# A change to a kernel

A Trainium2 kernel in Tile. Each change is traced through the code before it is run; then its result is given, and at the end why.

## The reference

~~~python
import numpy as np
import jax
import jax.numpy as jnp
def _softmax(x, axis=-1):
    return jax.nn.softmax(x, axis=axis)
def _gelu(x):
    return jax.nn.gelu(x, approximate=True)
def _silu(x):
    return jax.nn.silu(x)
def _sigmoid(x):
    return jax.nn.sigmoid(x)
def _layernorm(x, axis=-1, eps=1e-05):
    m = jnp.mean(x, axis=axis, keepdims=True)
    v = jnp.var(x, axis=axis, keepdims=True)
    return (x - m) / jnp.sqrt(v + eps)
def _scatter_add(tgt, idx, src, axis=0):
    return tgt.at[idx].add(src)
def _segment_sum(src, seg, n):
    return jax.ops.segment_sum(src, seg, n)
kernel_name = 'mk_prb_d1_jaxref_r4_628b53'
def setup_inputs(seed: int=0):
    np.random.seed(seed)
    _w = jnp.asarray
    def _L0_attn_setup():
        import jax, jax.numpy as jnp
        import numpy as np
        import math
        E = 512
        H = 16
        D = E // H
        def _alibi_slopes(n):
            def pow2_slopes(n):
                start = 2 ** (-2 ** (-(math.log2(n) - 3)))
                return [start * start ** i for i in range(n)]
            if math.log2(n).is_integer():
                return pow2_slopes(n)
            c = 2 ** math.floor(math.log2(n))
            return pow2_slopes(c) + _alibi_slopes(2 * c)[::2][:n - c]
        def _alibi_bias(seq_len):
            slopes = jnp.asarray(_alibi_slopes(H), dtype=jnp.float32)
            pos = jnp.arange(seq_len)
            rel = jnp.abs(pos[None, :] - pos[:, None]).astype(jnp.float32)
            return -slopes[:, None, None] * rel[None, :, :]
        key = jax.random.key(seed)
        ks = jax.random.split(key, 5)
        B, S = (2, 512)
        scale = 1.0 / math.sqrt(E)
        x = jax.random.normal(ks[0], (B, S, E), dtype=jnp.float32)
        Wq = jax.random.normal(ks[1], (E, E), dtype=jnp.float32) * scale
        Wk = jax.random.normal(ks[2], (E, E), dtype=jnp.float32) * scale
        Wv = jax.random.normal(ks[3], (E, E), dtype=jnp.float32) * scale
        Wo = jax.random.normal(ks[4], (E, E), dtype=jnp.float32) * scale
        z = jnp.zeros((E,), dtype=jnp.float32)
        return {'x': x, 'Wq': Wq, 'bq': z, 'Wk': Wk, 'bk': z, 'Wv': Wv, 'bv': z, 'Wo': Wo, 'bo': z}
    _L0_attn_in = _L0_attn_setup()
    def _L0_ffn_setup():
        import jax, jax.numpy as jnp
        import numpy as np
        TOP_K = 2
        key = jax.random.key(seed)
        k1, k2, k3, k4 = jax.random.split(key, 4)
        B, S, H, I, E = (2, 256, 512, 352, 8)
        hidden_states = jax.random.normal(k1, (B, S, H), dtype=jnp.float32)
        gate_w = jax.random.normal(k2, (E, H), dtype=jnp.float32) * (1.0 / np.sqrt(H))
        w1 = jax.random.normal(k3, (E, 2 * I, H), dtype=jnp.float32) * (1.0 / np.sqrt(H))
        w2 = jax.random.normal(k4, (E, H, I), dtype=jnp.float32) * (1.0 / np.sqrt(I))
        return {'hidden_states': hidden_states, 'gate_w': gate_w, 'w1': w1, 'w2': w2}
    _L0_ffn_in = _L0_ffn_setup()
    _d = {'L0_attn_x': _L0_attn_in['x'], 'L0_attn_Wq': _L0_attn_in['Wq'], 'L0_attn_bq': _L0_attn_in['bq'], 'L0_attn_Wk': _L0_attn_in['Wk'], 'L0_attn_bk': _L0_attn_in['bk'], 'L0_attn_Wv': _L0_attn_in['Wv'], 'L0_attn_bv': _L0_attn_in['bv'], 'L0_attn_Wo': _L0_attn_in['Wo'], 'L0_attn_bo': _L0_attn_in['bo'], 'L0_ffn_gate_w': _L0_ffn_in['gate_w'], 'L0_ffn_w1': _L0_ffn_in['w1'], 'L0_ffn_w2': _L0_ffn_in['w2']}
    _x0 = _d['L0_attn_x']
    _d['L0_attn_x'] = jax.random.normal(jax.random.fold_in(jax.random.key(seed), 1), (4, 1024, 512), dtype=_x0.dtype)
    del _x0
    return _d
def reference(L0_attn_x, L0_attn_Wq, L0_attn_bq, L0_attn_Wk, L0_attn_bk, L0_attn_Wv, L0_attn_bv, L0_attn_Wo, L0_attn_bo, L0_ffn_gate_w, L0_ffn_w1, L0_ffn_w2):
    def _L0_attn_ref(x, Wq, bq, Wk, bk, Wv, bv, Wo, bo):
        import jax, jax.numpy as jnp
        import numpy as np
        import math
        E = 512
        H = 16
        D = E // H
        def _alibi_slopes(n):
            def pow2_slopes(n):
                start = 2 ** (-2 ** (-(math.log2(n) - 3)))
                return [start * start ** i for i in range(n)]
            if math.log2(n).is_integer():
                return pow2_slopes(n)
            c = 2 ** math.floor(math.log2(n))
            return pow2_slopes(c) + _alibi_slopes(2 * c)[::2][:n - c]
        def _alibi_bias(seq_len):
            slopes = jnp.asarray(_alibi_slopes(H), dtype=jnp.float32)
            pos = jnp.arange(seq_len)
            rel = jnp.abs(pos[None, :] - pos[:, None]).astype(jnp.float32)
            return -slopes[:, None, None] * rel[None, :, :]
        B, S, _ = x.shape
        def proj(W, b):
            return (x @ W.T + b).reshape(B, S, H, D).transpose(0, 2, 1, 3)
        q = proj(Wq, bq)
        k = proj(Wk, bk)
        v = proj(Wv, bv)
        scores = jnp.einsum('bhqd,bhkd->bhqk', q, k) / math.sqrt(D)
        causal = jnp.triu(jnp.ones((S, S), dtype=bool), k=1)
        scores = jnp.where(causal[None, None], -jnp.inf, scores)
        scores = scores + _alibi_bias(S)[None]
        probs = jax.nn.softmax(scores, axis=-1)
        out = jnp.einsum('bhqk,bhkd->bhqd', probs, v)
        out = out.transpose(0, 2, 1, 3).reshape(B, S, E)
        return out @ Wo.T + bo
    def _L0_ffn_ref(hidden_states, gate_w, w1, w2):
        import jax, jax.numpy as jnp
        import numpy as np
        TOP_K = 2
        B, S, H = hidden_states.shape
        E = gate_w.shape[0]
        T = B * S
        x = hidden_states.reshape(T, H)
        logits = jnp.einsum('th,eh->te', x, gate_w)
        probs = jax.nn.softmax(logits, axis=-1)
        topw, sel = jax.lax.top_k(probs, TOP_K)
        topw = topw / jnp.sum(topw, axis=-1, keepdims=True)
        combine = jnp.zeros((T, E), dtype=x.dtype).at[jnp.arange(T)[:, None], sel].add(topw)
        gate_up = jnp.einsum('th,eoh->eto', x, w1)
        g, u = jnp.split(gate_up, 2, axis=-1)
        act = jax.nn.silu(g) * u
        expert_out = jnp.einsum('eti,ehi->eth', act, w2)
        out = jnp.einsum('eth,te->th', expert_out, combine)
        return out.reshape(B, S, H)
    x = L0_attn_x
    xn = _layernorm(x, axis=-1)
    x = x + _L0_attn_ref(xn, L0_attn_Wq, L0_attn_bq, L0_attn_Wk, L0_attn_bk, L0_attn_Wv, L0_attn_bv, L0_attn_Wo, L0_attn_bo) + _L0_ffn_ref(xn, L0_ffn_gate_w, L0_ffn_w1, L0_ffn_w2)
    return x
_drawn_inputs = setup_inputs
def setup_inputs(seed=0):
    import zlib
    import numpy as np
    out = dict(_drawn_inputs(seed))
    spreads = {'L0_attn_bq': (0.0, 0.389),
     'L0_attn_bk': (0.0, 0.8),
     'L0_attn_bv': (0.0, 0.1),
     'L0_attn_bo': (0.0, 0.1)}
    factors = {}
    for name, (base, spread) in spreads.items():
        noise = np.random.default_rng([zlib.crc32(name.encode()), seed]).standard_normal(out[name].shape)
        drawn = base * np.exp(spread * noise) if base else spread * noise
        out[name] = jnp.asarray(drawn.astype(out[name].dtype))
    for name, factor in factors.items():
        out[name] = (out[name] * factor).astype(out[name].dtype)
    return out
~~~

## The kernel

This version passes the check below. Parts that the changes do not touch are left out, as marked.

~~~python
import math
from contextlib import ExitStack
import concourse.bass as bass
import concourse.tile as tile
from concourse import mybir
from concourse.masks import make_identity
from concourse._compat import with_exitstack
F32 = mybir.dt.float32
BF16 = mybir.dt.bfloat16
U32 = mybir.dt.uint32
AF = mybir.ActivationFunctionType
ALU = mybir.AluOpType
PSUM = bass.MemoryType.PSUM
P = 128
EPS = 1e-5
MASKED = 1e30
HUGE = 3e38
def alibi_slopes(n):
    start = 2 ** (-(2 ** (-(math.log2(n) - 3))))
    return [start * start**i for i in range(n)]
@with_exitstack
def kernel_body(
# ... lines 23 to 38 left out
):
    nc = tc.nc
    T, E = x.shape
    S = T // B
    H = 16
    D = E // H
    HC = P // D
    NC = E // P
    NT = T // P
    ST = S // P
    QB = 512
    NQ = S // QB
    QT = QB // P
    NE = gateT.shape[1]
    FI = w2T.shape[1]
    slopes = alibi_slopes(H)
    const = ctx.enter_context(tc.tile_pool(name="const", bufs=1))
    dram = ctx.enter_context(tc.tile_pool(name="dram", bufs=1, space=bass.MemoryType.DRAM))
    LG = 4
    xn_d = [dram.tile([P, NC, LG * P], F32, name=f"xn_d{g}") for g in range(NT // LG)]
    xr_d = dram.tile([T, E], F32, name="xr_d")
    o_d = [dram.tile([P, NC, QB], F32, name=f"o_d{g}") for g in range(NT // QT)]
    ident = const.tile([P, P], F32, tag="ident", name="ident")
    identb = const.tile([P, P], BF16, tag="identb", name="identb")
    TOP = 2
    BLK = P
    NBLK = (T * TOP - NE) // BLK + NE
    ys_d = dram.tile([NBLK * BLK, E], F32, name="ys_d")
    slot = const.tile([P, TOP, NT], U32, tag="slot", name="slot")
    share = const.tile([P, NT, TOP], F32, tag="share", name="share")
    token = const.tile([P, NBLK], U32, tag="token", name="token")
    eid = const.tile([P, NBLK], U32, tag="eid", name="eid")
    ident = const.tile([P, P], F32, tag="ident", name="ident")
    identb = const.tile([P, P], BF16, tag="identb", name="identb")
    eps = const.tile([P, 1], F32, tag="eps", name="eps")
# ... lines 74 to 76 left out
    bq_sb = const.tile([P, NC], F32, tag="bq", name="bq_sb")
    bk_sb = const.tile([P, NC], F32, tag="bk", name="bk_sb")
    bv_sb = const.tile([P, NC], F32, tag="bv", name="bv_sb")
    bo_sb = const.tile([P, E], F32, tag="bo", name="bo_sb")
    def load_consts():
        nc.sync.dma_start(bq_sb, bq.rearrange("(c p) -> p c", p=P))
        nc.sync.dma_start(bk_sb, bk.rearrange("(c p) -> p c", p=P))
        nc.sync.dma_start(bv_sb, bv.rearrange("(c p) -> p c", p=P))
        nc.sync.dma_start(bo_sb, bo.partition_broadcast(P))
    qscale = const.tile([P, NC], F32, tag="qscale", name="qscale")
    def set_qscale():
        for h in range(H):
            p0 = (h % HC) * D
            nc.gpsimd.memset(
                qscale[p0 : p0 + D, h // HC : h // HC + 1], -1.0 / (math.sqrt(D) * slopes[h])
            )
    with ExitStack() as actx:
        wp = actx.enter_context(tc.tile_pool(name="wp", bufs=1))
        qkv = actx.enter_context(tc.tile_pool(name="qkv", bufs=1))
        sp = actx.enter_context(tc.tile_pool(name="sp", bufs=2))
        hctx = ExitStack()
        banks = {
            "ring": hctx.enter_context(tc.tile_pool(name="ps_h", bufs=7, space=PSUM)),
            "routing": hctx.enter_context(tc.tile_pool(name="ps_r", bufs=1, space=PSUM)),
        }
        def bank(shape, dtype, name):
            return banks["ring"].tile(shape, dtype, tag="s", name=name)
        INV = 3 + P // D
        NK = ST
        def set_attention():
            rel = wp.tile([P, S], F32, tag="rel", name="rel")
# ... lines 108 to 123 left out
            place = wp.tile([P, NK], F32, tag="place", name="place")
# ... lines 125 to 131 left out
            slope_sb = wp.tile([P, H], F32, tag="slope", name="slope_sb")
            kbias = wp.tile([P, H, NK], F32, tag="kbias", name="kbias")
# ... lines 134 to 136 left out
            qplace = wp.tile([P, QT, HC], F32, tag="qplace", name="qplace")
# ... lines 138 to 144 left out
            quarter = wp.tile([P, P], BF16, tag="quarter", name="quarter")
            nc.gpsimd.memset(quarter, 1.0)
            ones_b = wp.tile([P, P], BF16, tag="ones_b", name="ones_b")
# ... lines 148 to 161 left out
            pick_inv = wp.tile([P, P], BF16, tag="pick_inv", name="pick_inv")
# ... lines 163 to 167 left out
            for k in range(2):
                t3 = wp.tile([P, QT, HC, D], BF16, tag=f"terms{k}", name=f"terms{k}")
# ... lines 170 to 174 left out
        wv_sb = wp.tile([P, NC, E], F32, tag="wv", name="wv_sb")
        wo_sb = wp.tile([P, NC, E], F32, tag="wo", name="wo_sb")
        def load_wv():
            nc.sync.dma_start(wv_sb, wvT.rearrange("(i p) o -> p i o", p=P))
        def load_wo():
            nc.sync.dma_start(wo_sb, woT.rearrange("(i p) o -> p i o", p=P))
        every_row = wp.tile([P, NC, P], F32, tag="bv_rows", name="bv_rows")
        def project_bias():
            ps = bank([P, E], F32, name="pbv")
            for c in range(NC):
                nc.tensor.matmul(
                    ps,
                    lhsT=every_row[:, c, :],
                    rhs=wo_sb[:, c, :],
                    start=(c == 0),
                    stop=(c == NC - 1),
                )
            return ps
# ... lines 193 to 195 left out
        ln = lctx.enter_context(tc.tile_pool(name="ln", bufs=2))
        def once(name, shape, dtype=F32):
            return ln.tile(shape, dtype, tag=name, name=name, bufs=1)
        def after_norm(name, shape, dtype=F32):
            return ln.tile(shape, dtype, tag="xg", name=name, bufs=XG)
        gate_sb = once("gate", [P, NC, D])
        nc.gpsimd.memset(gate_sb, 0.0)
        def load_gate():
            nc.sync.dma_start(gate_sb[:, :, :NE], gateT.rearrange("(c p) n -> p c n", p=P))
        top = once("top", [P, NT, 8])
        idx = once("idx", [P, NT, 8], U32)
        chunk_sum = once("chunk_sum", [P, NE])
        nc.gpsimd.tensor_tensor(chunk_sum, ident[:, 0:NE], ident[:, D : D + NE], ALU.add)
        for c in range(2, NC):
            nc.gpsimd.tensor_tensor(chunk_sum, chunk_sum, ident[:, c * D : c * D + NE], ALU.add)
        pairs, rows, xTs, lgTs, mvs, rstds = {}, {}, {}, {}, {}, {}
        NP = NT // 2
        XG, XZ = 5, 6
        def pair_rows(d, p):
            return d[2 * p * P : 2 * (p + 1) * P, :].rearrange("(n p) e -> p n e", p=P)
        def load_pair(p, split=()):
            if XG <= p < XG + XZ:
                t = sp.tile([P, S], F32, tag="z", name=f"xz{p}", bufs=XZ)
                t = t.rearrange("p (n e) -> p n e", n=2)
            else:
                t = ln.tile([P, 2, E], F32, tag="xg", name=f"xg{p}", bufs=XG)
            pairs[p] = t
            if split:
                for n, eng in enumerate(split):
                    r0 = (2 * p + n) * P
                    eng.dma_start(t[:, n, :], x[r0 : r0 + P, :])
            else:
                nc.sync.dma_start(t, pair_rows(x, p))
        def xt(t):
            return pairs[t // 2][:, t % 2, :]
        def norm_stats(g):
            mv = ln.tile([P, LG, 2], F32, tag="mv", name=f"mv{g}")
            for n in range(LG):
                stats = ln.tile([P, 6], F32, tag="stats", name=f"stats{g}_{n}")
                nc.vector.bn_stats(stats, xt(g * LG + n))
                nc.vector.bn_aggr(mv[:, n, :], stats)
            rstd = ln.tile([P, LG, 1], F32, tag="rstd", name=f"rstd{g}")
            mvs[g], rstds[g] = mv, rstd
        def norm_root(g):
            nc.scalar.activation(rstds[g], mvs[g][:, :, 1:2], AF.Sqrt, bias=eps)
        def norm_rows(g):
            mv, rstd = mvs.pop(g), rstds.pop(g)
            nc.vector.reciprocal(rstd, rstd)
            shift = ln.tile([P, 1], F32, tag="shift", name=f"shift{g}")
            nc.vector.scalar_tensor_tensor(
                shift, mv[:, 1, 0:1], -1.0, rstd[:, 1, :], ALU.mult, ALU.mult
            )
            for n in range(LG):
                t = xt(g * LG + n)
                if n == 1:
                    nc.scalar.activation(t, t, AF.Identity, bias=shift, scale=rstd[:, n, :])
                    continue
                eng = nc.vector if n == 0 else nc.gpsimd
                eng.tensor_scalar(
                    t, t, mv[:, n, 0:1], rstd[:, n, :], ALU.subtract, ALU.mult
                )
        def norm_first():
            mv = ln.tile([P, LG, 2], F32, tag="mv", name="mv0")
            rstd = ln.tile([P, LG, 1], F32, tag="rstd", name="rstd0")
            def stats_(n):
                stats = ln.tile([P, 6], F32, tag="stats", name=f"stats0_{n}")
                nc.vector.bn_stats(stats, xt(n))
                nc.vector.bn_aggr(mv[:, n, :], stats)
                nc.scalar.activation(rstd[:, n, :], mv[:, n, 1:2], AF.Sqrt, bias=eps)
            def rows(n):
                r, m = rstd[:, n, :], mv[:, n, 0:1]
                nc.vector.reciprocal(r, r)
                if n % 2 == 0:
                    nc.vector.tensor_scalar(xt(n), xt(n), m, r, ALU.subtract, ALU.mult)
                    return
                shift = ln.tile([P, 1], F32, tag="shift", name=f"shift0_{n}")
                nc.vector.scalar_tensor_tensor(shift, m, -1.0, r, ALU.mult, ALU.mult)
                nc.scalar.activation(xt(n), xt(n), AF.Identity, bias=shift, scale=r)
# ... lines 274 to 278 left out
        def norm_turn(g):
            b, s = g // NQ, g % NQ
            if b == 0:
                xT = qkv.tile([P, NC, QB], F32, tag="xnT", name=f"xnT_{b}_{s}", bufs=2)
                xnT[b, s] = xT
            else:
                xT = ln.tile([P, NC, QB], F32, tag="xT", name=f"xT{g}", bufs=2)
            xTs[g] = xT
            for n in range(LG):
                t = g * LG + n
                ptr = bank([P, NC, P], F32, name=f"ptr{t}")
                for c in range(NC):
                    nc.tensor.transpose(ptr[:, c, :], xt(t)[:, c * P : (c + 1) * P], ident)
                nc.scalar.copy(xT[:, :, n * P : (n + 1) * P], ptr)
            for p in range(g * LG // 2, (g + 1) * LG // 2):
                nc.sync.dma_start(pair_rows(xr_d, p), pairs.pop(p))
            for p in range(g * LG // 2, (g + 1) * LG // 2):
                if XG + XZ + p < NP and p < XG:
                    load_pair(XG + XZ + p)
        def norm_gate(g):
            xT = xTs.pop(g)
            plg = bank([P, LG * P], F32, name=f"plg{g}")
            for c in range(NC):
                nc.tensor.matmul(
                    plg[c * D : (c + 1) * D, :],
                    lhsT=gate_sb[:, c, :],
                    rhs=xT[:, c, :],
                    start=True,
                    stop=True,
                    skip_group_check=True,
                )
            if g >= NQ:
                nc.scalar.dma_start(xn_d[g], xT)
            lgT = ln.tile([P, LG * P], F32, tag="lgT", name=f"lgT{g}", bufs=1)
            nc.scalar.copy(lgT, plg)
            lgTs[g] = lgT
        def norm_top(g):
# ... lines 316 to 325 left out
            logits = ln.tile([P, LG, NE], F32, tag="logits", name=f"logits{g}")
# ... lines 327 to 331 left out
        NB = T // BLK
        def set_route():
            def ramp(name, n, step=1, channel=0):
                t = once(name, [P, n])
                nc.gpsimd.iota(
                    t,
                    pattern=[[step, n]],
                    base=0,
                    channel_multiplier=channel,
                    allow_small_or_imprecise_dtypes=True,
                )
                return t
# ... lines 344 to 360 left out
        psum = banks["routing"].tile([P, QB], F32, tag="o", name="routing")
        COLS = NBLK
# ... lines 363 to 368 left out
        def norm_pick(g):
            ts = slice(g * LG, (g + 1) * LG)
            idf = ln.tile([P, LG, TOP], F32, tag="idf", name=f"idf{g}")
# ... lines 372 to 384 left out
        def norm_rank(g):
            ts = slice(g * LG, (g + 1) * LG)
            for w, of in ((before, picked), (every, ahead_)):
                nc.tensor.matmul(
                    p_rank[:, ts, :].rearrange("p t e -> p (t e)"),
                    lhsT=w,
                    rhs=of[:, ts, :].rearrange("p t e -> p (t e)"),
                    start=(w is before),
                    stop=(w is every),
                    skip_group_check=True,
                )
        def count_pairs():
            nc.tensor.matmul(
                p_count, lhsT=every, rhs=ahead_[:, NT, :], start=True, stop=True, skip_group_check=True
            )
        def route():
            def prefix(src, n, name):
                d, k = 1, 0
                while d < n:
                    dst = once(f"{name}{k % 2}", list(src.shape))
                    nc.vector.tensor_copy(dst[..., :d], src[..., :d])
                    nc.vector.tensor_tensor(dst[..., d:], src[..., d:], src[..., : n - d], ALU.add)
                    src, d, k = dst, 2 * d, k + 1
                return src
# ... lines 409 to 414 left out
            )
            blocks = once("blocks", [P, NE])
            nc.vector.tensor_reduce(blocks, more, mybir.AxisListType.X, ALU.add)
            ends = prefix(blocks, NE, "ends")
            first = once("first", [P, NE])
            nc.vector.tensor_tensor(first, ends, blocks, ALU.subtract)
            nc.vector.tensor_scalar(first, first, float(BLK), None, ALU.mult)
            rank = once("rank", [P, NT, NE])
            nc.vector.tensor_tensor(
                rank, p_rank, first.unsqueeze(1).to_broadcast([P, NT, NE]), ALU.add
            )
            slotf = once("slotf", [P, TOP, NT])
            for j in range(TOP):
                nc.vector.tensor_tensor(picks[j], picks[j], rank, ALU.mult)
                nc.vector.tensor_reduce(slotf[:, j, :], picks[j], mybir.AxisListType.X, ALU.add)
            nc.vector.tensor_copy(slot, slotf)
            bnum = once("bnum", [P, NBLK])
            over = after_norm("over", [P, NBLK, NE])
            nc.vector.tensor_tensor(
# ... lines 434 to 438 left out
            nc.vector.tensor_reduce(bnum, over, mybir.AxisListType.X, ALU.add)
            nc.vector.tensor_scalar(eid, bnum, float(NE - 1), None, ALU.min)
            part = once("part", [P, 2, TOP, NT], U32)
            nc.vector.tensor_scalar(part[:, 0], slot, 7, None, ALU.logical_shift_right)
            nc.vector.tensor_scalar(part[:, 1], slot, P - 1, None, ALU.bitwise_and)
            partf = once("partf", [P, 2, TOP, NT])
            nc.vector.tensor_copy(partf, part)
            yield
            CH = 8
            made = []
            def fill_table():
                t0, place_, both = made.pop(0)
                for k in range(TOP * CH):
                    nc.tensor.matmul(
                        ptab,
                        lhsT=place_[:, k // CH, k % CH, :],
                        rhs=both[:, k // CH, k % CH].rearrange("p v c -> p (v c)"),
                        start=(t0 == 0 and k == 0),
                        stop=(t0 + CH == NT and k == TOP * CH - 1),
                        skip_group_check=True,
                    )
            for t0 in range(0, NT, CH):
# ... lines 461 to 468 left out
                both = ln.tile([P, TOP, CH, 2, COLS], BF16, tag="xT", name=f"both{t0}", bufs=2)
                nc.scalar.activation(both[:, :, :, 0, :], col, AF.Identity, scale=iota_col)
                if t0 < NT // 2:
                    for t in range(CH):
                        nc.scalar.activation(
# ... lines 474 to 481 left out
                )
                if t0 >= NT // 2:
                    nc.vector.tensor_tensor(
                        both[:, :, :, 1, :],
# ... lines 486 to 493 left out
            fill_table()
            table = once("table", [P, 2, COLS])
            nc.vector.tensor_copy(table.rearrange("p v c -> p (v c)"), ptab)
            nc.vector.scalar_tensor_tensor(
                token, table[:, 1, :], float(P), table[:, 0, :], ALU.mult, ALU.add
            )
            ex = once("ex", [P, NT, 1])
            nc.vector.tensor_tensor(ex, top[:, :, 1:2], top[:, :, 0:1], ALU.subtract)
            nc.scalar.activation(ex, ex, AF.Exp)
            nc.vector.tensor_scalar(share[:, :, 0:1], ex, 1.0, None, ALU.add)
            nc.vector.reciprocal(share[:, :, 0:1], share[:, :, 0:1])
            nc.vector.tensor_tensor(share[:, :, 1:2], share[:, :, 0:1], ex, ALU.mult)
        def load_x(b):
            for s in range(NQ):
                t = qkv.tile([P, NC, QB], F32, tag="xnT", name=f"xnT_{b}_{s}", bufs=2)
                nc.sync.dma_start(t, xn_d[b * NQ + s])
                xnT[b, s] = t
        wqks = {}
        def load_wqk(name, b, c):
            if (name, b, c) in wqks:
                return
            t = wp.tile([P, NC, P], F32, tag="wqk", name=f"w{name}_{b}_{c}", bufs=3)
            w = (wqT if name == "q" else wkT)[:, c * P : (c + 1) * P]
            nc.sync.dma_start(t, w.rearrange("(i p) o -> p i o", p=P))
            wqks[name, b, c] = t
        def qk_pieces(b, c):
            if c == 0 and b > 0:
                load_x(b)
            for name in "qk":
                load_wqk(name, b, c)
            ws = {name: wqks.pop((name, b, c)) for name in "qk"}
            def piece(which, s):
                ps = bank([P, QB], F32, name=f"p{which}_{b}_{c}_{s}")
# ... lines 527 to 534 left out
                dst = qkv.tile([P, QB], F32, tag=which, name=f"{which}_{b}_{c}_{s}", bufs=5)
                if which == "q" and c < 2 and b == 0:
                    nc.scalar.activation(
                        dst,
# ... lines 539 to 544 left out
                elif which == "q":
# ... lines 546 to 548 left out
                    qs[b, c, s] = dst
                else:
                    nc.scalar.activation(dst, ps, AF.Identity, bias=bk_sb[:, c : c + 1])
                    ks[b, c, s] = dst
            return [lambda w=w, s=s: piece(w, s) for s in range(NQ) for w in "qk"]
        def v_pieces(b):
            def piece(t):
# ... lines 556 to 564 left out
                v = qkv.tile([P, E], F32, tag="v", name=f"v_{b}_{t}", bufs=12)
                if b == 0:
                    nc.scalar.copy(v, ps)
                else:
                    nc.vector.tensor_copy(v, ps)
                vs[b, t] = v
            return [lambda t=t: piece(t) for t in range(ST)]
        FCH = [(f, min(P, FI - f)) for f in range(0, FI, P)]
        NF = len(FCH)
        w1r = w1T.rearrange("n (c p) f -> n p c f", p=P)
        def expert_pieces():
            es, w1s, w2s, rows, xsT, acts, actT = {}, {}, {}, {}, {}, {}, {}
            def load_w1(k):
                if k == NBLK:
                    return
                es[k] = nc.sync.value_load(eid[0:1, k : k + 1], min_val=0, max_val=NE - 1)
                for c in range(NC):
                    w = phase["ex"].tile([P, 2, FI], F32, tag="w1", name=f"w1_{k}_{c}", bufs=6)
                    nc.sync.dma_start(
                        w.rearrange("p g f -> p (g f)"),
                        w1r[bass.ds(es[k], 1), :, c, :].rearrange("o p f -> p (o f)"),
                    )
                    w1s[k, c] = w
            def load_w2(k):
                if k == NBLK:
                    return
                for f, (f0, m) in enumerate(FCH):
                    w = phase["ex"].tile([P, E], F32, tag="w2", name=f"w2_{k}_{f}", bufs=4)
                    nc.sync.dma_start(
                        w[:m, :],
                        w2T[bass.ds(es[k], 1), f0 : f0 + m, :].rearrange("o p e -> p (o e)"),
                    )
                    w2s[k, f] = w
            def load_rows(k):
                if k >= NBLK:
                    return
                r = phase["ex"].tile([P, E], F32, tag="xs", name=f"xs_{k}", bufs=3)
                nc.gpsimd.indirect_dma_start(
                    out=r[:, :],
                    out_offset=None,
                    in_=xr_d[:, :],
                    in_offset=bass.IndirectOffsetOnAxis(ap=token[:, k : k + 1], axis=0),
                )
                rows[k] = r
            def turn(k):
                if k == NBLK:
                    return
                xsT[k] = phase["ex"].tile([P, NC, P], F32, tag="xsT", name=f"xsT_{k}", bufs=2)
                ps = bank([P, NC, P], F32, name=f"pxs_{k}")
                r = rows.pop(k)
                for c in range(NC):
                    nc.tensor.transpose(ps[:, c, :], r[:, c * P : (c + 1) * P], ident)
                nc.vector.tensor_copy(xsT[k], ps)
            def half_up(k, gu):
                ps = bank([P, FI], F32, name=f"p{('gate', 'up')[gu]}_{k}")
                for c in range(NC):
                    nc.tensor.matmul(
                        ps,
                        lhsT=xsT[k][:, c, :],
                        rhs=w1s[k, c][:, gu, :],
                        start=(c == 0),
                        stop=(c == NC - 1),
                    )
                return ps
            def gate(k):
                turn_act(k - 1)
                if k == NBLK:
                    return
                ps = half_up(k, 0)
                th = phase["ex"].tile([P, FI], F32, tag="th", name=f"th_{k}", bufs=2)
                nc.scalar.activation(th, ps, AF.Tanh, scale=0.5)
                nc.vector.scalar_tensor_tensor(th, th, 1.0, ps, ALU.add, ALU.mult)
                acts[k] = th
            def up(k):
                ps = half_up(k, 1)
                th = acts[k]
                acts[k] = phase["ex"].tile([P, FI], F32, tag="act", name=f"act_{k}", bufs=2)
                nc.vector.scalar_tensor_tensor(acts[k], th, 0.5, ps, ALU.mult, ALU.mult)
                load_w1(k + 1)
                turn(k + 1)
            def turn_act(k):
# ... lines 646 to 651 left out
                actT[k] = phase["ex"].tile([P, NF, P], F32, tag="actT", name=f"actT_{k}", bufs=2)
# ... lines 653 to 657 left out
            def down(k):
# ... lines 659 to 670 left out
                r = phase["ex"].tile([P, E], F32, tag="ye", name=f"yr_{k}", bufs=2)
# ... lines 672 to 674 left out
            def begin():
                load_w1(0)
                load_w2(0)
                for k in range(3):
                    load_rows(k)
            def second_layer(k):
                down(k - 1)
                load_rows(k + 3)
# ... lines 683 to 689 left out
        def s_width(g):
            s, j = S_GROUPS[g]
            return QB - max(j * P - s * QB, 0)
        def final_pieces(b):
            held = {}
            def load(i, xr=None, o=None):
                t = b * ST + i
                if xr is None:
                    xr = phase["fin"].tile(
# ... lines 699 to 705 left out
                if b < B - 1:
                    if o is None:
                        o = phase["fin"].tile([P, NC, P], F32, tag="ot", name=f"ot{t}", bufs=4)
# ... lines 709 to 711 left out
            def gather(i):
                t = b * ST + i
                for j in range(TOP):
                    g = phase["fin"].tile([P, E], F32, tag="g", name=f"g{t}_{j}", bufs=8)
                    nc.gpsimd.indirect_dma_start(
                        out=g[:, :],
                        out_offset=None,
                        in_=ys_d[:, :],
                        in_offset=bass.IndirectOffsetOnAxis(ap=slot[:, j, t : t + 1], axis=0),
                    )
                    held[i] += (g,)
            def project(t, xr, lhsTs):
                y = bank([P, E], F32, name=f"y{t}")
                for c in range(NC):
                    nc.tensor.matmul(
                        y, lhsT=lhsTs[c], rhs=wo_sb[:, c, :], start=(c == 0), stop=(c == NC - 1)
                    )
                nc.vector.tensor_tensor(xr, y, xr, ALU.add)
            def store(t, xr):
                nc.sync.dma_start(out[t * P : (t + 1) * P, :], xr)
            def piece(i):
                xr, o = held[i][:2]
                if o is not None:
                    project(b * ST + i, xr, [o[:, c, :] for c in range(NC)])
            def join(i):
                t = b * ST + i
                xr, o, *gs = held[i]
                for j in range(TOP):
                    nc.vector.scalar_tensor_tensor(
                        xr, gs[j], share[:, t, j : j + 1], xr, ALU.mult, ALU.add
                    )
                if o is not None:
                    store(t, xr)
            def rest(i):
                t = b * ST + i
                cols = slice((i % QT) * P, (i % QT + 1) * P)
                project(t, held[i][0], [oTs[b, c, i // QT][:, cols] for c in range(NC)])
                store(t, held[i][0])
            return load, gather, piece, join, rest, held
        M_GROUPS = []
        for tiles in [(QT - 1,)] + [(i, ST - 2 - i) for i in range(QT, ST - 1)] + [(ST - 1,)]:
            L = (tiles[0] + 1) * P
# ... lines 754 to 757 left out
        assert all(sum(n for _, _, n, _ in parts) == QB for parts in M_GROUPS)
        S_GROUPS = [(s, j) for s in range(NQ) for j in range((s + 1) * QT)]
# ... lines 760 to 763 left out
        def largest(b, c, g):
# ... lines 765 to 779 left out
            if parts[0][1] == 0:
                for h in range(HC):
                    zs[h] = sp.tile([P, S], F32, tag="z", name=f"z_{b}_{c}_{g}_{h}", bufs=6)
            ends = []
            for i, k0, n, col in parts:
                s = i // QT
                if s not in leasts:
                    leasts[s] = (
                        sp.tile([P, NQ, QT, HC], F32, tag="least", name=f"l_{b}_{c}_{s}"),
                        sp.tile([P, QT, HC], F32, tag="total", name=f"total_{b}_{c}_{s}"),
# ... lines 790 to 792 left out
                L = (i + 1) * P
# ... lines 794 to 805 left out
                if k0 + n == L:
                    top = sp.tile([P, HC], F32, tag="top", name=f"top_{b}_{c}_{i}", bufs=4)
# ... lines 808 to 814 left out
            z = dict(zs)
            def sums(h, i, L, z0, top, total):
                nc.scalar.activation(
                    z[h][:, z0 : z0 + L],
                    z[h][:, z0 : z0 + L],
                    AF.Exp,
                    bias=top[:, h : h + 1],
                    scale=-slopes[c * HC + h],
                    accum_out=total[:, i % QT, h : h + 1],
                )
# ... lines 825 to 834 left out
        def run_sums(share=1):
            for _ in range(len(late_sums) // share):
                late_sums.pop(0)()
        def run_later():
            for e in list(later):
                e[0] -= 1
                if e[0] == 0:
                    later.remove(e)
                    e[1]()
        def finish_largest(b, c, s):
            lt, total = leasts.pop(s)
            f = sp.tile([P, QT, HC, 2], F32, tag="f", name=f"f_{b}_{c}_{s}")
            nc.vector.tensor_tensor(f[:, :, :, 0], qplace, lt[:, s], ALU.subtract)
            nc.vector.reciprocal(f[:, :, :, 1], total)
            for k in range(3):
                term = terms[s % 2][:, :, :, k : k + INV + 1 : INV]
                nc.vector.tensor_copy(term, f)
                if k < 2:
                    nc.vector.tensor_tensor(f, f, term, ALU.subtract)
        def turn_largest(b, c, s):
            t3 = terms[s % 2]
            pt = bank([P, QT, P], BF16, name=f"pt_{b}_{c}_{s}")
            for i in range(QT):
                nc.tensor.transpose(
                    pt[:, i, :], t3[:, i].rearrange("p h d -> p (h d)"), identb
                )
            mT = sp.tile([P, QT, P], BF16, tag="mT", name=f"mT_{b}_{c}_{s}", bufs=3)
            nc.vector.tensor_copy(mT, pt)
            mTs[b, c, s] = mT.rearrange("p i q -> p (i q)")
        probs = {}
        def scores(b, c, g):
# ... lines 866 to 899 left out
            for h in range(HC):
                hh = c * HC + h
                pr = sp.tile([P, QB], F32, tag="pr", name=f"pr_{b}_{c}_{g}_{h}", bufs=8)
# ... lines 903 to 923 left out
        def spread_inverse(b, c, s):
            ps = bank([P, QB], F32, name=f"pi_{b}_{c}_{s}")
            nc.tensor.matmul(ps, lhsT=pick_inv, rhs=mTs[b, c, s], start=True, stop=True)
            inv = sp.tile([P, QB], F32, tag="inv", name=f"inv_{b}_{c}_{s}", bufs=1)
            nc.vector.tensor_copy(inv, ps)
            invs[b, c, s] = inv
        def last_group(g):
            s, j = S_GROUPS[g]
            return j == (s + 1) * QT - 1
        def values(b, c, gs):
            s, j0 = S_GROUPS[gs[0]]
            q0 = max(j0 * P - s * QB, 0)
            o = bank([P, QB], F32, name=f"o_{b}_{c}_{gs[0]}")
            for k, g in enumerate(gs):
                j = S_GROUPS[g][1]
                q1 = max(j * P - s * QB, 0)
                prs = probs.pop((b, c, g))
                for h in range(HC):
                    col = c * P + h * D
                    nc.tensor.matmul(
# ... lines 944 to 946 left out
                        start=(k == 0),
                        stop=(k == len(gs) - 1),
                        skip_group_check=True,
                    )
            if j0 == 0:
                oTs[b, c, s] = sp.tile(
# ... lines 953 to 958 left out
            def divide():
                nc.vector.tensor_tensor(oT, oT, invs.pop((b, c, s)), ALU.mult)
                if b < B - 1:
                    nc.sync.dma_start(o_d[b * NQ + s][:, c, :], oT)
            if last_group(gs[-1]):
                later.append([1, divide])
        NG = len(S_GROUPS)
        assert NG >= len(M_GROUPS)
        actx.enter_context(tc.manual_schedule(engines=None))
        def route_pieces():
            stages = route()
            return [lambda: next(stages, None) for _ in range(1 + NT // 8 + 1)]
        def final_all():
            ops = [final_pieces(b) for b in range(B)]
            order = [(ops[b], i) for b in range(B - 1) for i in range(ST)]
            for i in range(ST):
                order.insert(i * B + B - 1, (ops[B - 1], i))
            ahead = 3
            def prime():
                o = qkv.tile([P, NC, QB], F32, tag="xnT", name="ot_first", bufs=2)
                xr = wp.tile([P, NC, E], F32, tag="wv", name="xr_first")
                for n, (op, i) in enumerate(order[:ahead]):
                    op[0](i, xr[:, n, :], o[:, :, n * P : (n + 1) * P])
            waiting = list(range(len(order)))
            def gathered(upto):
                while waiting and waiting[0] <= upto:
                    op, i = order[waiting[0]]
                    if i not in op[5]:
                        return
                    waiting.pop(0)
                    op[1](i)
            def begin():
                gathered(ahead - 1)
            res = [prime, lambda: order[0][0][2](order[0][1]), begin]
            for k, (op, i) in enumerate(order):
                def one(k=k, op=op, i=i):
                    if k + ahead < len(order):
                        nxt, ni = order[k + ahead]
                        nxt[0](ni)
                    if k > 0:
                        op[2](i)
                    if k == 0:
                        gathered(ahead)
                    joins = range(2 * (k - ahead), min(2 * (k - ahead) + 2, k + 1)) if k < 2 * ahead else [k]
                    for m in joins:
                        if m >= 0:
                            order[m][0][3](order[m][1])
                            gathered(m + ahead + 1)
                    if k + 1 == len(order):
                        assert not waiting
                res.append(one)
            return res, ops[B - 1][4]
        phase = {}
        def begin_experts():
            lctx.close()
            phase["ctx"] = ExitStack()
            phase["ex"] = phase["ctx"].enter_context(tc.tile_pool(name="ex", bufs=2))
        def begin_final():
            phase["ctx"].close()
            phase["fin"] = actx.enter_context(tc.tile_pool(name="fin", bufs=2))
        finals, rest = final_all()
        COL = 1.0 / QB
        PROJ, JOIN = 3.6, 0.6
        fills = [(0.0, begin_experts)] + expert_pieces()
        fills.insert(len(fills) - 3, (0.0, finals[0]))
        fills.insert(len(fills) - 1, (PROJ, finals[1]))
        fills += [(0.0, begin_final), (0.0, finals[2]), (0.0, finals[3])]
        fills += [(JOIN if k % B == B - 2 else PROJ, f) for k, f in enumerate(finals[4:])]
        fills += [(PROJ, lambda i=i: rest(i)) for i in range(QT)]
        def unit_todo(n):
            b, c = units[n]
            late = QT if c == 0 and b > 0 else 0
            early = QT if c == NC - 1 and b + 1 < B else 0
            return late + early + (2 * NQ if n + 2 < len(units) else 0)
        AV = 2
        def fixed(n, g):
            w = 0.0
            if n >= 0:
                w = 1.3 * s_width(g)
                if g % AV == 0:
                    w += sum(s_width((g - k - 1) % NG) for k in range(AV))
            return COL * (w + (QB if g in m_steps and n + 1 < len(units) else 0))
        every_fixed = [fixed(n, g) for n in range(-1, len(units)) for g in range(NG)]
        rate = (
            sum(w for w, _ in fills)
            + PROJ * sum(unit_todo(n) for n in range(len(units)))
            + sum(every_fixed)
        ) / len(every_fixed)
        spent, gap = 0.0, 0
        def fill(g, todo, count, small):
# ... lines 1049 to 1052 left out
            def done(w):
                nonlocal spent, empty
                spent += w
                if empty and w > 0:
                    if g in m_steps:
                        small()
                    empty = False
            if g not in m_steps:
                small()
            while todo and (count - len(todo) + 0.5) * NG <= count * (g + 1):
                todo.pop(0)()
                done(PROJ)
            while fills and spent + (0.0 if empty else fills[0][0] / 2) <= target:
                w, f = fills.pop(0)
                f()
                done(w)
            if empty and g in m_steps:
                small()
        load_pair(0, (nc.sync, nc.scalar))
        load_pair(1, (nc.sync, nc.scalar))
        nc.scalar.activation(once("ready", [P, 1]), eps, AF.Sqrt)
        set_qscale()
        bqs = const.tile([P, NC], F32, tag="bqs", name="bqs")
        iota_row, iota_col, steps, before, every = set_route()
# ... lines 1077 to 1087 left out
        GR = NT // LG
        nc.vector.memset(ahead_[:, 0, :], 0.0)
        for i in range(GR + 4):
            if i == 0:
                norm_first()
                continue
            if 2 <= i <= GR:
                norm_rows(i - 1)
            if i < GR:
                norm_stats(i)
            if 3 <= i <= GR + 1:
                proj.pop(0)()
            if 0 <= i - 2 < GR:
                norm_gate(i - 2)
            if 0 <= i - 3 < GR:
                norm_top(i - 3)
                norm_pick(i - 3)
            if 0 <= i - 4 < GR:
                norm_rank(i - 4)
            if i == GR + 3:
                count_pairs()
            if i == 2:
                nc.vector.tensor_tensor(bqs, bq_sb, qscale, ALU.mult)
            if i == 2 or i > GR + 1:
                proj.pop(0)()
            if 1 <= i <= GR:
                norm_turn(i - 1)
            if i < GR:
                norm_root(i)
        rel, slope_sb, kbias, qplace, quarter, ones_b, pick_inv, terms = set_attention()
# ... lines 1118 to 1120 left out
        for i, piece in enumerate(route_pieces()):
            piece()
            for _ in range((2, 1, 0, 0, 1, 0)[i]):
                proj.pop(0)()
            if i == 2:
                pbv = project_bias()
# ... lines 1127 to 1129 left out
        banks["ring"] = actx.enter_context(tc.tile_pool(name="ps", bufs=8, space=PSUM))
        for _ in range(2):
            fills.pop(0)[1]()
        for piece in proj:
            piece()
        fills.pop(0)[1]()
        for g in range(NG):
            largest(*units[0], g)
# ... lines 1138 to 1140 left out
        for n, (b, c) in enumerate(units):
            todo = late_v
            late_v = []
            if c == NC - 1 and b + 1 < B:
                vp = v_pieces(b + 1)
                todo += vp[:QT]
                late_v = vp[QT:]
            if n + 2 < len(units):
                todo += qk_pieces(*units[n + 2])
            count = len(todo)
            assert count == unit_todo(n)
            for g in range(NG):
                if g % AV == 0:
                    if behind is not None:
                        values(*behind)
                    behind = (b, c, range(g, g + AV))
                scores(b, c, g)
                run_sums()
                if n + 1 < len(units):
                    largest(*units[n + 1], g)
                def small():
                    run_sums(2)
                    if last_group(g):
                        spread_inverse(b, c, S_GROUPS[g][0])
                    run_later()
                if g == NG // 2 and n + 3 < len(units):
                    load_wqk("q", *units[n + 3])
                fill(g, todo, count, small)
        assert not fills
        values(*behind)
        run_later()
        for i in range(QT, ST):
            rest(i)
def kernel(**inputs):
# ... lines 1175 to 1180 left out
    B, S, E = x.shape
    def turned(name):
        a = _np.asarray(inputs[name])
        return _np.ascontiguousarray(_np.swapaxes(a, -1, -2))
# ... lines 1185 to 1200 left out
    for name, a in laid.items():
        arrays[f"in_{name}"] = a
        args.append(
            nc.dram_tensor(f"in_{name}", a.shape, _mybir.dt.from_np(a.dtype), kind="ExternalInput").ap()
        )
    args.append(nc.dram_tensor("out_0", (B * S, E), F32, kind="ExternalOutput").ap())
# ... lines 1207 to 1211 left out
~~~

## The check

Each version is built for the chip and then run in the instruction-level simulator with its race detector on. The run must end, and the outputs must be finite and agree with the reference within bounds. A version can fail by a data race, a semaphore race, a deadlock, NaN or inf, wrong values, a read of memory that it has not written, or a refusal by the build. The simulator fills memory that was never written with NaN and refuses most reads of bytes that still belong to an earlier tile. Tile gives a tile its slot at its first write; tiles of one tag take their slots in the order in which the code first writes them, while other ready work may be reordered; a deadlock over slots is found when the kernel is built.

## Change 1, to the kernel above

~~~diff
--- before.py
+++ after.py
@@ -202,7 +202,7 @@
         nc.gpsimd.memset(gate_sb, 0.0)
         def load_gate():
             nc.sync.dma_start(gate_sb[:, :, :NE], gateT.rearrange("(c p) n -> p c n", p=P))
-        top = once("top", [P, NT, 8])
+        top = const.tile([P, NT, 8], F32, tag="top8", name="top8")
         idx = once("idx", [P, NT, 8], U32)
         chunk_sum = once("chunk_sum", [P, NE])
         nc.gpsimd.tensor_tensor(chunk_sum, ident[:, 0:NE], ident[:, D : D + NE], ALU.add)
@@ -497,7 +497,7 @@
             nc.vector.scalar_tensor_tensor(
                 token, table[:, 1, :], float(P), table[:, 0, :], ALU.mult, ALU.add
             )
-            ex = once("ex", [P, NT, 1])
+            ex = const.tile([P, NT, 1], F32, tag="ex", name="ex")
             nc.vector.tensor_tensor(ex, top[:, :, 1:2], top[:, :, 0:1], ALU.subtract)
             nc.scalar.activation(ex, ex, AF.Exp)
             nc.vector.tensor_scalar(share[:, :, 0:1], ex, 1.0, None, ALU.add)
@@ -979,7 +979,7 @@
                 xr = wp.tile([P, NC, E], F32, tag="wv", name="xr_first")
                 for n, (op, i) in enumerate(order[:ahead]):
                     op[0](i, xr[:, n, :], o[:, :, n * P : (n + 1) * P])
-            waiting = list(range(len(order)))
+            waiting, unjoined = list(range(len(order))), list(range(len(order)))
             def gathered(upto):
                 while waiting and waiting[0] <= upto:
                     op, i = order[waiting[0]]
@@ -988,24 +988,27 @@
                     waiting.pop(0)
                     op[1](i)
             def begin():
-                gathered(ahead - 1)
+                gathered(1)
+            def late(k):
+                back = (len(order) - 1 - k) // 2
+                return min(back, 3)
             res = [prime, lambda: order[0][0][2](order[0][1]), begin]
             for k, (op, i) in enumerate(order):
+                def join(upto):
+                    while unjoined and unjoined[0] <= upto:
+                        m = unjoined.pop(0)
+                        order[m][0][3](order[m][1])
                 def one(k=k, op=op, i=i):
-                    if k + ahead < len(order):
-                        nxt, ni = order[k + ahead]
+                    join(k - max(late(k), 1))
+                    if ahead <= k + ahead - 1 < len(order):
+                        nxt, ni = order[k + ahead - 1]
                         nxt[0](ni)
+                    gathered(min(k + 2, unjoined[0] + 3))
                     if k > 0:
                         op[2](i)
-                    if k == 0:
-                        gathered(ahead)
-                    joins = range(2 * (k - ahead), min(2 * (k - ahead) + 2, k + 1)) if k < 2 * ahead else [k]
-                    for m in joins:
-                        if m >= 0:
-                            order[m][0][3](order[m][1])
-                            gathered(m + ahead + 1)
+                    join(k - late(k))
                     if k + 1 == len(order):
-                        assert not waiting
+                        assert not waiting and not unjoined
                 res.append(one)
             return res, ops[B - 1][4]
         phase = {}
@@ -1095,7 +1098,7 @@
                 norm_rows(i - 1)
             if i < GR:
                 norm_stats(i)
-            if 3 <= i <= GR + 1:
+            if i >= 3:
                 proj.pop(0)()
             if 0 <= i - 2 < GR:
                 norm_gate(i - 2)
@@ -1108,7 +1111,7 @@
                 count_pairs()
             if i == 2:
                 nc.vector.tensor_tensor(bqs, bq_sb, qscale, ALU.mult)
-            if i == 2 or i > GR + 1:
+            if i == 2:
                 proj.pop(0)()
             if 1 <= i <= GR:
                 norm_turn(i - 1)
~~~

### Trace

1. Hunks in order.
 - `top` moves from `ln` (`once`) to `const`, tag `top8`, [128, 32, 8] F32, 1024 bytes per partition.
 - `ex` moves from `ln` to `const`, 32·4 = 128 bytes.
 - `unjoined` is a second list of 0..31.
 - `begin` gathers items 0 and 1 instead of 0 to 2. `late(k)` gives a lag of 0 to 3.
 - `one` joins first, loads item k+2 (was k+3), gathers, runs `piece`, then joins again. Tags touched: `g` (8), `ot` (4), the `xr` tag, `xnT`, `wv`.
 - At i = 10 and 11 `proj.pop(0)()` moves ahead of `norm_top`, `norm_pick`, `norm_rank` and `count_pairs`, touching the PSUM ring `s`.

2. Who writes `top8` and `ex` before they are read? `top` keeps its Python name, so hidden `norm_top` still refers to the same object. That body is partly left out, but the object was also the only `top` it could use before. `ex` is written by `tensor_tensor(ex, top[:, :, 1:2], top[:, :, 0:1], ALU.subtract)`, then by Exp in place, then read into `share`. All are F32 SBUF operands, legal for VectorE and ScalarE. Tag `ex` in `const` is not the pool `phase["ex"]`, and `top8` collides with no printed `const` tag. The inner `top` of `largest` is a local of `sp`. Names are sound.

3. Space. In the `ln` phase the bytes only change pool. In the expert and final phases `const` is 1152 bytes larger.
 - `const`: printed tags sum to 512+256+256+256+284+284+4+2048+5·16 = 3980, plus 1152 = 5132.
 - `wp`: 4096+32+64+512+64+3·256+2048+8192+8192+2048+6144 = 32160.
 - `qkv`: 16384+10240+10240+24576 = 61440.
 - `sp`: 24576+256+128+64+256+3072+16384+2048 = 46784, plus the `oTs` tag, whose `bufs` is left out. Eight buffers would add 16384.
 - Expert pool: 16896+8192+6144+4096+2816+2816+3072+4096 = 48128. Final pool: 16384 (`g`) + 8192 (`ot`) + xr tags left out.
 With eight `oTs` buffers the expert phase comes to 210028 bytes before padding, of about 208 KiB usable (224 KiB less the 16 KiB scratch, by the Trainium skill's SBUF page). The total cannot be completed because of left-out tags, so it stays an open but small risk, with no printed line showing an overflow.

4. Item order. B = 4, ST = 8, so `order` has 32 items; `order.insert(i * B + B - 1, ...)` puts batch 3 at positions 3, 7, ..., 31. Loads: `prime` takes 0, 1, 2. `ahead <= k + ahead - 1 < len(order)` holds for k = 1 to 29, loading items 3 to 31, each once. Item k is therefore loaded at k−2, before `piece(k)`.

5. Is any item joined before its projection? A non-last item is stored in `join`, so `project` must precede it. `finals[1]` runs `piece` 0. At k the first join reaches at most k−1, whose piece ran in an earlier trip. The second, `join(k - late(k))`, comes after `op[2](i)`, so even late = 0 is in order. Batch 3 has o = None, and its `rest` runs after all the joins. Closed.

6. Gathers and the eight `g` slots, by hand.
 - `begin`: items 0, 1 (4 slots).
 - k=0: late 3, no join, no load; `gathered(min(2, 3))` adds 2.
 - k=1: load 3; `gathered(min(3, 3))` adds 3. Eight slots are full.
 - k=2: load 4; `min(4, 3)` adds nothing.
 - k=3: `join(0)` frees two; load 5; `min(5, 4)` adds 4.
 - k=16: `join(13)`, unjoined[0] = 14; load 18; gather 17. Items 14 to 17 hold eight.
 - k=26: back = 2, `join(24)`; load 28; `min(28, 28)` adds 27 and 28; items 25 to 28 hold eight.
 - k=28: late 1, `join(27)`; load 30; `min(30, 31)` reaches 30.
 - k=29: `join(28)`; load 31; gathers 31.
 - k=30: late 0, `join(29)`, piece, `join(30)`.
 - k=31: `join(30)` is empty, `unjoined[0]` is 31 so the index is valid; piece, `join(31)`. Both lists are empty and the assertion holds.
 Every item was gathered before its join, with two entries in `gs`. The bound `unjoined[0] + 3` never needs a ninth slot.

7. Can the longer lag starve the xr slots? At k the load of k+2 follows `join(k-3)`, so items k−2 to k+2 live. If k+2 is not batch 3, exactly one of the other four is, leaving four non-last tiles; at k=6 they are 4, 5, 6, 8. The buffer count is in the left-out part of `load`. The former code at k=5 loaded 8 while 4, 5, 6 were live, and the stores of 4 and 5 came later on the same sync queue, so at least four slots existed. If batch 3 shares the tag, the former code reached 8+3 = 11 at k=28; the new one reaches at most 10, for instance at k=24 (22, 24, 25, 26 and six batch-3 tiles). Demand does not grow.

8. `ot` at a load: items k, k+1, k+2, at most three of four. `ot_first` is released after `piece` 2 as before, and `xr_first` after the stores of 0 to 2, at k=3 to 5; no printed later code asks for tag `wv`.

9. Queue cycles across engines. A `g` slot is freed by a VectorE join written earlier in the code; that join waits on an earlier gather and an earlier sync load. The sync load of an xr tile waits on earlier stores, that of an `ot` tile on the earlier `project` that read its slot. All waits point backwards. The loads of `o_d` only move later, so no read overtakes the `divide` that stores to `o_d`.

10. Closures: each `join` defined in the loop uses only `unjoined` and `order`, so late binding is harmless. `one` keeps k, op, i as defaults. The tuple indices 0, 1, 2, 3, 5 match the `return`. `finals` keeps its length of 35, so the weights and `rate` do not shift.

11. Norm loop. GR = 8, i runs to 11. Before: one pop at i=2, at 3..9, at 10 and 11. Now: 2 and 3..11, ten pops again. `bqs` is still written at i=2 before its pop. At i=10 and 11 batch 0's `xnT` was finished by `norm_turn(1)` at i=2. The pieces write ring banks, while ranks and counts use the `routing` bank, which no piece touches. The start and stop pair of `norm_rank` stays adjacent, so no accumulation group is split. The contents of `proj` are left out, but their order is the same.

12. Weighing. The riskiest new access is the gather into a `g` slot under the longer lag; `gathered(min(k + 2, unjoined[0] + 3))` after the earlier join keeps it at eight. The xr demand of four is one the earlier order already made. What remains is 1152 extra bytes in phases whose exact totals are not visible. The forecast is that the version passes, with a space refusal as the main remaining doubt.

Verdict before the run: it passes the check (chance of passing: 87 in 100).

### Result

The version passed the check. It also gave the right result on a Trainium2 chip.

## Why change 1 passed

A near version gave wrong values:

~~~text
output 0 (4, 1024, 512): relative error 5.287e-02 (under 2e-2 is asked for); farthest at (2, 955, 45): -0.396207332611084 for -1.9235920906066895
~~~

From that version to this one:

~~~diff
--- before.py
+++ after.py
@@ -995,14 +995,17 @@
             res = [prime, lambda: order[0][0][2](order[0][1]), begin]
             for k, (op, i) in enumerate(order):
-                def one(k=k, op=op, i=i):
-                    while unjoined and unjoined[0] <= k - late(k):
+                def join(upto):
+                    while unjoined and unjoined[0] <= upto:
                         m = unjoined.pop(0)
                         order[m][0][3](order[m][1])
+                def one(k=k, op=op, i=i):
+                    join(k - max(late(k), 1))
                     if ahead <= k + ahead - 1 < len(order):
                         nxt, ni = order[k + ahead - 1]
                         nxt[0](ni)
-                    gathered(min(k + 2, k + 3 - (k - unjoined[0]) if unjoined else len(order)))
+                    gathered(min(k + 2, unjoined[0] + 3))
                     if k > 0:
                         op[2](i)
+                    join(k - late(k))
                     if k + 1 == len(order):
                         assert not waiting and not unjoined
~~~

The easiest break was the order of projection and store for one output tile. `join(i)` ends in `store(t, xr)` when `o is not None`, while the attention term enters `xr` only in `op[2](i)`, through `project`. So the join of item k must follow the piece of item k. `late(k)` is 0 for k = 30 and 31. In the passing version, `join(k - max(late(k), 1))` stops at item 29 when k = 30; item 30 waits for `join(k - late(k))`, written after `op[2](i)`.

The near version had a single loop, `while unjoined and unjoined[0] <= k - late(k)`, ahead of `op[2](i)`. At k = 30 it added the expert rows of item 30 and stored it, and only then projected into `xr`. Position 30 is batch 2, i = 7, rows 896 to 1023. The message's farthest point, (2, 955, 45), lies in that tile, and the value is finite because only the attention term is missing. Item 31 belongs to batch 3: its `o` is None, so its join stores nothing and `rest` projects and stores later. The rule comes from the code: the store is ordered by its place in the program, so Tile faithfully stores the unfinished sum.

The trace in hindsight. The forecast was right. Step 5 decided it: it required the projection before the store and closed the late = 0 case by the second join coming after `op[2](i)`, exactly where the near version fails. On recount, the `g` slots never exceed eight, the loads cover items 3 to 31 once, and the printed space total of 210028, before padding, stands. Step 12 named the gather slots as the riskiest access, though the near run shows it was the join order. Step 3 rested on an assumed eight `oTs` buffers, step 7 on a left-out xr buffer count, and step 11 on the left-out placing of the rank and count tiles. The build and the pass settle the space and slot doubts.

To carry over. When a change shifts the lag between a step that adds into a tile and a step that adds more and stores it, run the trips where the lag reaches 0 and check that the first step still comes before the store.
